# A change to a kernel

A Trainium2 kernel in raw Bass. Each change is traced through the code before it is run; then its result is given, and at the end why.

## The inputs

From the reference program:

~~~python
kernel_name = 'mk_hybrid_d1_jaxref_r8_8c681b'
~~~

The reference program's inputs, by name, type and shape:

~~~text
L0_attn_a_x: float32 [16, 256, 128]
L0_attn_a_gamma: float32 [1, 1, 128]
L0_attn_a_beta: float32 [1, 1, 128]
L0_attn_a_w_qkv: float32 [128, 384]
L0_attn_a_w_out: float32 [128, 128]
L0_attn_a_b_out: float32 [128]
L0_attn_b_w_qkv: float32 [384, 128]
L0_attn_b_b_qkv: float32 [384]
L0_attn_b_w_o: float32 [128, 128]
L0_attn_b_b_o: float32 [128]
L0_attn_b_w_iq: float32 [256, 128]
L0_attn_b_b_iq: float32 [256]
L0_attn_b_w_ik: float32 [64, 128]
L0_attn_b_b_ik: float32 [64]
L0_attn_b_w_iw: float32 [4, 128]
L0_attn_b_b_iw: float32 [4]
L0_ffn_Wr: float32 [128, 8]
L0_ffn_br: float32 [8]
L0_ffn_W1: float32 [8, 128, 512]
L0_ffn_b1: float32 [8, 512]
L0_ffn_W2: float32 [8, 512, 128]
L0_ffn_b2: float32 [8, 128]
~~~

## The kernel

This version passes the check below. Parts that the changes do not touch are left out, as marked.

~~~python
from contextlib import ExitStack
import numpy as np
import concourse.bass as bass
from concourse import mybir
F32 = mybir.dt.float32
BF16 = mybir.dt.bfloat16
I32 = mybir.dt.int32
U32 = mybir.dt.uint32
ALU = mybir.AluOpType
ACT = mybir.ActivationFunctionType
AX = mybir.AxisListType
P = 128
B, S, D = 16, 256, 128
C = S // P
T = B * C
TOKENS = B * S
HEADS, DIM_HEAD = 4, 32
IDX_HEADS, IDX_DIM, TOP_K = 4, 64, 32
E, F = 8, 512
FC = F // P
NT = T + E - 1
RAISED = {0: (1,), 1: (2, 3), 2: (4,), 3: (5,), 4: (6,), 5: (7,)}
SHIFTED = {0: (0,), 1: (1,), 2: (2, 3), 3: (4,), 4: (5,), 5: (6,), 6: (7,)}
TURN, HEAD = 8, 8
LIST, EXPERTS = 32, 20
TE_LEN = 48
EARLY = 24
EPS = 1e-5
ROW = 2 * D + 1
NEG = -3.0e38
KEEP_SLOTS, KEEP_ROUTE, KEEP_RANK, KEEP_GATHER, KEEP_STATS, KEEP_START = 22, 28, 8, 44, 14, 12
AHEAD = (3, 8)
MAGIC = 1.5 * 2.0**30
W1_AT, B1_AT, B2_AT, W2_AT = 0, F, F + FC, F + FC + D
W1_LEN, W_LEN = W2_AT, W2_AT + F
CONSTS = [("ident", P), ("blocks", P), ("ones", P), ("below", P), ("cos", S), ("sin", S), ("jth", TE_LEN),
          ("down", E), ("keep", E * T), ("step", E), ("part", 1)]
FIRST = 3 * P
CONST_AT, CONST_LEN = {}, 0
for _name, _len in CONSTS:
    CONST_AT[_name] = (CONST_LEN, CONST_LEN + _len)
    CONST_LEN += _len
def constant_table():
    half = D // 2
    inv = (1.0 / 10000.0 ** (np.arange(half, dtype=np.float32) / np.float32(half))).astype(np.float32)
    ang = (np.arange(S, dtype=np.float32)[:, None] * inv[None, :]).astype(np.float32)
    cos, sin = np.cos(ang).T, np.sin(ang).T
    rows = np.arange(P)
    t = {
        "ident": np.eye(P),
        "blocks": rows[:, None] // DIM_HEAD == rows[None, :] // DIM_HEAD,
        "below": np.where(rows[:, None] < rows[None, :], 0.0, -1.0),
        "ones": np.ones((P, P)),
        "cos": np.concatenate([cos, cos]),
        "sin": np.concatenate([-sin, sin]),
        "jth": np.broadcast_to(np.arange(TE_LEN) * P, (P, TE_LEN)),
        "down": np.broadcast_to(E - np.arange(E), (P, E)),
        "keep": np.broadcast_to(np.arange(E * T) % T != 0, (P, E * T)),
        "step": np.broadcast_to(np.arange(E) * P, (P, E)),
        "part": rows[:, None],
    }
    return np.concatenate([np.asarray(t[n], np.float32).reshape(P, -1) for n, _ in CONSTS], axis=1)
class Step:
    def __init__(self, base, unroll=1, turn=0):
        self.base, self.unroll, self.turn = base, unroll, turn
    def item(self, lag):
        return self.base - lag + self.unroll * self.turn
    def slot(self, lag, ring):
        return (self.base - lag) % ring
    def lap(self, lag, ring):
        return (self.base - lag) // ring + self.unroll // ring * self.turn
    def on(self, lag, items):
        return not isinstance(self.turn, int) or 0 <= self.base - lag < items
def steps(eng, items, lag, head, unroll, ahead=0):
    turns = (items - ahead - head) // unroll
    for s in range(head):
        yield Step(s)
    with eng.Fori(0, turns) as turn:
        for k in range(unroll):
            yield Step(head + k, unroll, turn)
    for s in range(head + turns * unroll, items + lag):
        yield Step(s)
def after(eng, sem, count):
    if not isinstance(count, int) or count > 0:
        eng.wait_ge(sem, count)
def alone(eng, sem, count, passed):
    if isinstance(count, int):
        after(eng, sem, count)
    else:
        eng.wait_ge(sem, count)
        eng.sem_inc(passed, 1)
def build(nc, x, w_attn, w_idx, w_experts, b1_cols, b2, w_router, cols, b_out, b_o, b_iw, b_r, consts, out):
    with ExitStack() as ctx:
        def sb(name, shape, dt=F32):
            return ctx.enter_context(nc.sbuf_tensor(name, shape, dt))
        def sem(name):
            return ctx.enter_context(nc.semaphore(name))
        def sems(name, n):
            return [sem(f"{name}{i}") for i in range(n)]
        bank = [ctx.enter_context(nc.psum_tensor(f"bank{i}", [P, 512], F32)) for i in range(8)]
        rows_dram = [nc.dram_tensor(f"rows{i}", [TOKENS, ROW], F32, kind="Internal").ap() for i in range(2)]
        x2_dram = nc.dram_tensor("x2", [TOKENS, D], F32, kind="Internal").ap()
        X = sb("X", [P, T, D])
        cst = sb("cst", [P, CONST_LEN])
        WE = sb("WE", [P, E, W_LEN])
        WA = sb("WA", [P, 4 * D])
        WR = sb("WR", [P, E])
        COL = sb("COL", [P, 10])
        WB = sb("WB", [P, 10 * D])
        WVO = sb("WVO", [P, D])
        bout_bc = sb("bout_bc", [P, D])
        bo_bc = sb("bo_bc", [P, D])
        bv_bc = sb("bv_bc", [P, D])
        bv_rep = sb("bv_rep", [P, P])
        biw_bc = sb("biw_bc", [P, IDX_HEADS])
        br_bc = sb("br_bc", [P, E])
        zero = sb("zero", [P, 1])
        exp0 = sb("exp0", [P, 1])
        far = sb("far", [P, 1])
        mhalf = sb("mhalf", [P, 2, T // 4])
        eps = sb("eps", [P, 2 * C])
        xf = [sb(f"xf{i}", [P, C, D]) for i in range(2)]
        xfT = [sb(f"xfT{i}", [P, S]) for i in range(2)]
        stat3 = sb("stat3", [P, C, 6])
        mv3 = [sb(f"mv3_{i}", [P, C, 2]) for i in range(2)]
        vpe3 = sb("vpe3", [P, C])
        rs3 = [sb(f"rs3_{i}", [P, C]) for i in range(2)]
        logits = sb("logits", [P, T, E])
        def const(name):
            a, b = CONST_AT[name]
            return cst[:, a:b]
        ident, ones = const("ident"), const("ones")
        mv1 = sb("mv1", [P, T, 2])
        stat1 = sb("stat1", [P, T, 6])
        v1 = sb("v1", [P, 2, T])
        r1 = sb("r1", [P, 2, T])
        xs = sb("xs", [P, 2, T])
        xa = [sb(f"xa{i}", [P, C, D]) for i in range(2)]
        xaT = [sb(f"xaT{i}", [P, S]) for i in range(4)]
        kneg = [sb(f"kneg{i}", [P, 1]) for i in range(2)]
        ekT = [sb(f"ekT{i}", [P, S]) for i in range(2)]
# ... lines 142 to 158 left out
        pb = sb("pb", [P, E])
        slot_tab = sb("slot_tab", [P, P, T], BF16)
        tile_tab = sb("tile_tab", [P, T, T], BF16)
        col128 = sb("col128", [P, T], BF16)
        tile_of = sb("tile_of", [P, T], BF16)
        place = sb("place", [P, T], BF16)
        oneh_slot = sb("oneh_slot", [P, P, T], BF16)
        is_tile = sb("is_tile", [P, T, T], BF16)
        oneh_tile = sb("oneh_tile", [P, 2, T, T], BF16)
# ... lines 168 to 179 left out
        G_RING = 4
# ... lines 181 to 222 left out
        for n in "ab":
            tails.append({k: sem(f"{n}t_{k}") for k in
                          ("x", "st", "xf", "T", "xfT", "R", "lg") + (("mv", "ve", "rs") if n == "a" else ())} | {
                          "store": sems(f"{n}t_store", 2), "rest": sem(f"{n}t_rest")})
        rt = {k: sem(f"r_{k}") for k in ("v", "sub", "exp", "exp0", "gate", "rank", "tot", "tab", "tiles", "part", "col", "slots",
                                        "inv", "idx", "te", "mask")}
        ffns = [{k: sem(f"f{n}_{k}") for k in
# ... lines 230 to 235 left out
        def xrows(dram, b, lo, hi):
            return dram[bass.ds(b * S, S), lo:hi].rearrange("(c p) d -> p c d", p=P)
        def tiles(b):
            return bass.ds(b * C, C)
        def late(b):
            return bank[2] if isinstance(b, int) and b >= B - 3 and b % 2 else bank[6]
        def loaded(engine, table, at, count, top):
            _, values = nc.values_load_multi_w_load_instructions(
                table[0:1, bass.ds(at, count)], engines=(engine,), min_val=0, max_val=top,
                skip_runtime_bounds_check_because="they were clamped when they were written")
            return values
        def incidences(eng, lag):
            yield from (Step(s) for s in range(NT + lag))
        def opens(st, lag):
            return st.base <= T and ((st.base - HEAD) % TURN == 0 or st.base == lag or st.base == T)
        block = ctx.enter_context(nc.Block())
        @block.sync
        def _(sp):
# ... lines 254 to 272 left out
            def store_rows(n, st, lag, x_of):
                t, dram = tails[n], rows_dram[n]
                b, r = st.item(lag), st.slot(lag, 2)
                sp.wait_ge(t["xf"], b + 1)
                sp.dma_start(xrows(dram, b, 0, D), xf[r][:, :, :]).then_inc(t["store"][r], 16)
                sp.wait_ge(t["x"], b + 1)
                sp.dma_start(xrows(dram, b, D, 2 * D), x_of(b, r)).then_inc(t["store"][r], 16)
            def store_gates(n):
                for k, (lo, hi) in enumerate(((0, EARLY), (EARLY, T))):
                    sp.wait_ge(rt["gate"], 2 * n + k + 1)
                    sp.dma_start(rows_dram[n][lo * P:hi * P, 2 * D:ROW].rearrange("(c p) d -> p c d", p=P),
                                 gate[:, lo:hi].unsqueeze(2), allow_slow_non_contiguous=True).then_inc(tails[n]["rest"], 16)
            for st in steps(sp, B, 0, 4, 2):
                store_rows(0, st, 0, lambda b, r: X[:, tiles(b), :])
# ... lines 287 to 298 left out
        def _(pool):
# ... lines 300 to 302 left out
            pool.memset(mhalf[:, :, :], -0.5).then_inc(c_half, 1)
            pool.iota(slot_tab[:, :, :], [[-1, P], [0, T]], base=-1, channel_multiplier=0,
                      allow_small_or_imprecise_dtypes=True).then_inc(rt["tab"], 1)
            pool.iota(tile_tab[:, :, :], [[1, T], [0, T]], base=0, channel_multiplier=0,
# ... lines 307 to 311 left out
            def deviations(g, lo=0, hi=per):
                cs = slice(g * per + lo, g * per + hi)
                pool.wait_ge(a_var, g + 1)
                pool.tensor_tensor(r1[:, :, cs], v1[:, :, cs], mhalf[:, :, lo:hi], ALU.pow).then_inc(a_pow, 1)
            deviations(0, 0, C)
            deviations(0, C)
            def rstd(t, vpe, mv, rs, b, r):
                pool.wait_ge(t["mv"], b + 1)
                after(pool, t["rs"], b)
                pool.tensor_tensor(vpe[:, :], mv[r][:, :, 1], eps[:, 0:C], ALU.add).then_inc(t["ve"], 1)
                pool.wait_ge(t["ve"], b + 1)
                after(pool, t["xf"] if "xf" in t else t["xb"], b - 1)
                pool.tensor_tensor(rs[r][:, :], vpe[:, :], mhalf[:, 0, 0:C], ALU.pow).then_inc(t["rs"], 1)
            for st in steps(pool, B, 3, 7, 4, ahead=1):
                for g in RAISED.get(st.base, ()):
                    deviations(g)
                if st.on(1, B):
# ... lines 329 to 331 left out
                    pool.tensor_tensor(xres[r][:, :, :], xres[r][:, :, :],
                                       bout_bc[:, :].unsqueeze(1).to_broadcast([P, C, D]), ALU.add).then_inc(a_xres, 1)
                if st.on(3, B):
                    rstd(tails[0], vpe3, mv3, rs3, st.item(3), st.slot(3, 2))
# ... lines 336 to 357 left out
            def gather_x(b):
                r = b % 2
                after(pool, b_["x"][r], 16 * C * (b // 2))
                for c in range(C):
                    t = b * C + c
                    pool.indirect_dma_start(X[:, t, :], None, x2_dram,
                                            bass.IndirectOffsetOnAxis(ap=pidx[:, t:t + 1], axis=0)
                                            ).then_inc(b_["x"][r], 16)
            def inverse_std(u):
                r = u % 2
                lo, hi = (0 if u + 2 < B else C), (2 * C if u >= 2 else C)
                pool.wait_ge(b_["mv"], u + 3)
                after(pool, b_["xb"], min(u + 1, B))
                after(pool, tails[1]["xf"], u - 3)
                pool.tensor_tensor(vpe2[r][:, lo:hi], mv2[r][:, lo:hi, 1], eps[:, lo:hi], ALU.add).then_inc(b_["ve"], 1)
                pool.wait_ge(b_["ve"], u + 3)
                pool.tensor_tensor(rs2[r][:, lo:hi], vpe2[r][:, lo:hi], mhalf[:, 0, lo:hi], ALU.pow).then_inc(b_["rs"], 1)
            def add_heads(b, r, c):
                pool.wait_ge(b_["prt"], C * b + c + 1)
                after(pool, b_["s1"], C * (b - 1))
                pool.tensor_tensor(head_sum[r][:, c, :], part[r][:, c, 0, :], part[r][:, c, 1, :],
                                   ALU.add).then_inc(b_["hs"], 1)
# ... lines 380 to 387 left out
            for s in range(B + 2):
                b, r = s, s % 2
                if b < B:
                    after(pool, tails[1]["xf"], b - 2)
                    pool.wait_ge(b_["pje"], 8 * b + 7)
                    pool.tensor_tensor(qk[r][:, 0:2, :], qk[r][:, 0:2, :], const("cos").unsqueeze(1).to_broadcast([P, 2, S]),
                                       ALU.mult).then_inc(b_["rp"], 1)
                    pool.tensor_tensor(qk[r][:, 2:4, :], qk[r][:, 2:4, :], const("sin").unsqueeze(1).to_broadcast([P, 2, S]),
                                       ALU.mult).then_inc(b_["rp"], 1)
                    add_heads(b, r, 0)
                    pool.wait_ge(b_["rp"], 2 * (b + 1))
                    after(pool, b_["S"], C * (b - 1))
                    pool.tensor_tensor(qr[r][:, :, :], qk[r][:, 0:2, :], qk[r][:, 2:4, :], ALU.add).then_inc(b_["qr"], 1)
                    add_heads(b, r, 1)
                inverse_std(s)
                if b + 3 < B:
                    gather_x(b + 3)
                if b < B:
                    after(pool, tails[1]["xf"], b - 1)
                    pool.wait_ge(b_["xb"], b + 1)
                    pool.tensor_tensor(X[:, b * C:(b + 1) * C, :], X[:, b * C:(b + 1) * C, :],
                                       bo_bc[:, :].unsqueeze(1).to_broadcast([P, C, D]), ALU.add).then_inc(b_["xo"], 1)
            experts_pool(1)
        @block.tensor
        def _(pe):
            def router(n, b, r, where, spare=0):
                t = tails[n]
                pe.wait_ge(t["xfT"], b + 1)
                after(pe, t["lg"], b - spare)
                for c in range(C):
                    mm = pe.matmul(where[:, c * E:(c + 1) * E], xfT[r][:, c * P:(c + 1) * P], WR[:, :], start=True, stop=True)
                mm.then_inc(t["R"], 1)
            def keep_clock(count, where):
                for i in range(count):
                    pe.transpose(where, ident, ident)
            def turn_xf(n, b, r, where, spare=0):
                t = tails[n]
                pe.wait_ge(t["xf"], b + 1)
                after(pe, t["xfT"], b - spare)
                after(pe, t["lg"], b - spare)
                for c in range(C):
                    mm = pe.transpose(where[:, c * P:(c + 1) * P], xf[r][:, c, :], ident)
                mm.then_inc(t["T"], 1)
            pe.wait_ge(ld_c, 48)
            keep_clock(KEEP_START, bank[7][:, 0:P])
            for st in steps(pe, B, 6, 7, 4, ahead=1):
                b, r = st.item(0), st.slot(0, 2)
                if st.on(0, B):
                    pe.wait_ge(a_xa, b + 1)
                    after(pe, a_xaT, b)
                    for c in range(C):
                        mm = pe.transpose(bank[2][:, c * P:(c + 1) * P], xa[r][:, c, :], ident)
                    mm.then_inc(a_T, 1)
                if st.on(1, B):
                    p, q = st.item(1), st.slot(1, 2)
                    pe.wait_ge(a_exp, p + 1)
                    after(pe, a_ek, p)
                    for c in range(C):
                        mm = pe.transpose(bank[5][:, c * P:(c + 1) * P], ekT[q][:, c * P:(c + 1) * P], ident)
                    mm.then_inc(a_ekT, 1)
                if st.on(2, B):
                    p, q = st.item(2), st.slot(2, 2)
                    pe.wait_ge(a_cm, p + 1)
                    pe.matmul(bank[3][:, D:2 * D], cm[q][:, :], WA[:, 3 * D:4 * D], start=True, stop=True).then_inc(a_G, 1)
                if st.base == 6:
                    pe.wait_ge(ld_w, 64)
                if st.base >= B + 2:
                    if st.on(5, B):
                        keep_clock(3, bank[1][:, 0:P])
                        turn_xf(0, st.item(5), st.slot(5, 2), late(st.item(5)), 1)
                if st.on(6, B):
                    router(0, st.item(6), st.slot(6, 2), late(st.item(6))[:, S:S + C * E],
                           int(st.base >= B + 4))
                if st.on(0, B):
                    k = st.slot(0, 4)
                    pe.wait_ge(a_xaT, b + 1)
                    after(pe, a_exp, b)
                    pe.matmul(bank[0][:, 0:S], WA[:, D:2 * D], xaT[k][:, :], start=True, stop=True).then_inc(a_K, 1)
                    after(pe, a_va, b)
                    for c in range(C):
                        mm = pe.matmul(bank[1][:, c * D:(c + 1) * D], xaT[k][:, c * P:(c + 1) * P],
                                       WA[:, 2 * D:3 * D], start=True, stop=True)
                    mm.then_inc(a_V, 1)
                if st.on(2, B):
                    p, q = st.item(2), st.slot(2, 2)
                    pe.wait_ge(a_Gs, p + 1)
                    after(pe, a_Hs, p)
                    pe.matmul(bank[7][:, 0:D], WA[:, 0:D], Gs[q][:, :], start=True, stop=True).then_inc(a_H, 1)
                if st.on(5, B) and st.base < B + 2:
                    turn_xf(0, st.item(5), st.slot(5, 2), bank[6])
                if st.on(1, B):
                    p, q = st.item(1), st.slot(1, 2)
                    pe.wait_ge(a_ek, p + 1)
                    pe.wait_ge(a_va, p + 1)
                    after(pe, a_Gs, p)
                    for c in range(C):
                        mm = pe.matmul(bank[3][:, 0:D], va[q][:, c, :], ek[q][:, c, :], start=(c == 0), stop=(c == C - 1))
                    mm.then_inc(a_ctx, 1)
                if st.on(2, B):
                    p, q = st.item(2), st.slot(2, 2)
                    pe.wait_ge(a_Hs, p + 1)
                    after(pe, tails[0]["x"], p)
                    for c in range(C):
                        mm = pe.matmul(bank[4][:, c * D:(c + 1) * D], xaT[st.slot(2, 4)][:, c * P:(c + 1) * P], Hs[q][:, :],
                                       start=True, stop=True)
                    mm.then_inc(a_out, 1)
            def route_tensor(n):
                keep_clock(KEEP_RANK, bank[1][:, 0:P])
                pe.wait_ge(rt["rank"], n + 1)
                pe.matmul(bank[0][:, 0:E], const("below"), incl[:, :, T - 1], start=True, stop=True)
                pe.matmul(bank[0][:, E:2 * E], ones, incl[:, :, T - 1], start=True, stop=True).then_inc(rt["tot"], 1)
                if n == 0:
                    pe.wait_ge(ld_wb, 48)
                    pe.wait_ge(b_["row"], 1)
                    pe.matmul(bank[3][:, 0:D], bv_rep[:, :], WB[:, 7 * D:8 * D], start=True, stop=True)
                    pe.matmul(bank[4][:, 0:D], WB[:, 8 * D:9 * D], WB[:, 7 * D:8 * D], start=True, stop=True).then_inc(b_["wvo"], 1)
                keep_clock(KEEP_SLOTS, bank[2][:, 0:P])
                pe.wait_ge(rt["part"], n + 1)
                pe.wait_ge(rt["col"], n + 1)
                for c in range(T):
                    if c % (T // 2) == 0:
                        pe.wait_ge(rt["slots"], 2 * n + c // (T // 2) + 1)
                    mm = pe.matmul(bank[1][:, 0:2 * T].rearrange("p (a j) -> p a j", a=2), oneh_slot[:, :, c],
                                   oneh_tile[:, :, :, c], start=(c == 0), stop=(c == T - 1))
                mm.then_inc(rt["inv"], 1)
                keep_clock(KEEP_ROUTE, bank[2][:, 0:P])
            def experts_tensor(n):
                f = ffns[n]
                pe.wait_ge(rt["te"], n + 1)
                for s in range(NT + 2):
                    st = Step(s)
                    if s == 0:
                        tile = loaded(mybir.EngineType.PE, ti, 0, LIST, T - 1)
                        expert = loaded(mybir.EngineType.PE, te, 0, EXPERTS, E - 1)
                    if s - 1 == LIST:
                        tile = loaded(mybir.EngineType.PE, ti, LIST, NT - LIST, T - 1)
                    if s - 2 == EXPERTS:
                        expert = loaded(mybir.EngineType.PE, te, EXPERTS, NT - EXPERTS, E - 1)
                    if st.on(0, T):
                        j, r = st.item(0), st.slot(0, 2)
                        g = st.slot(0, G_RING)
                        pe.wait_ge(f["g"][g], 16 * (st.lap(0, G_RING) + 1))
                        after(pe, f["xgT"], j - 1)
                        pe.transpose(bank[6 + r][:, 0:P], xg[:, j, 0:D], ident).then_inc(f["T"], 1)
                    if st.on(1, NT):
                        j, r = st.item(1), st.slot(1, 2)
                        pe.wait_ge(f["xgT"], min(j + 1, T))
                        pe.wait_ge(f["w1"], j + 1)
                        after(pe, f["hA"], 2 * (j - 1))
                        after(pe, f["hV"], 2 * (j - 1))
                        moving = xgT[:, bass.ds(tile[(s - 1) % LIST], 1), :].rearrange("p a d -> p (a d)")
                        for k in range(FC):
                            mm = pe.matmul(bank[r + 2 * (k // 2)][:, k % 2 * P:(k % 2 + 1) * P],
                                           w1[st.slot(1, 4)][:, k * P:(k + 1) * P], moving, start=True, stop=True)
                            if k % 2:
                                mm.then_inc(f["H"], 1)
                    if st.on(2, NT):
                        j, r = st.item(2), st.slot(2, 2)
                        pe.wait_ge(f["hA"], 2 * (j + 1))
                        pe.wait_ge(f["hV"], 2 * (j + 1))
                        after(pe, f["yb"], j - 1)
                        for k in range(FC):
                            mm = pe.matmul(bank[4 + r][:, 0:D], hT[r][:, k, :],
                                           WE[:, bass.ds(expert[(s - 2) % EXPERTS], 1), W2_AT + k * D:W2_AT + (k + 1) * D
                                              ].rearrange("p a d -> p (a d)"), start=(k == 0), stop=(k == FC - 1))
                        mm.then_inc(f["Y"], 1)
            route_tensor(0)
            experts_tensor(0)
            pe.wait_ge(ffns[0]["y"], NT)
            pe.wait_ge(b_["vo"], 2)
            keep_clock(KEEP_GATHER, bank[4][:, 0:P])
            pe.wait_ge(b_["x"][0], 16 * C)
            keep_clock(KEEP_STATS, bank[4][:, 0:P])
            def turn_rows(b, r):
                pe.wait_ge(b_["xb"], b + 1)
                for c in range(C):
                    mm = pe.transpose(bank[4][:, c * P:(c + 1) * P], xb[r][:, c, :], ident)
                mm.then_inc(b_["T"], 1)
            turn_rows(0, 0)
            for st in (Step(s) for s in range(B + 4)):
                def project(pair):
                    b, r = st.item(0), st.slot(0, 2)
                    after(pe, b_["pje"], 8 * b + 2 * (pair - 1))
                    for i in (2 * pair, 2 * pair + 1):
                        to = bank[2 + pair % 2][:, i % 2 * S:(i % 2 + 1) * S]
                        if i < 7:
                            mm = pe.matmul(to, WB[:, i * D:(i + 1) * D], xbT[r][:, :], start=True, stop=True)
                        else:
                            for c in range(C):
                                mm = pe.matmul(to[:, c * D:(c + 1) * D], xbT[r][:, c * P:(c + 1) * P], WVO[:, :],
                                               start=True, stop=True)
                    mm.then_inc(b_["pj"], 1)
                def turn_probabilities(b, r, c):
                    pe.wait_ge(b_["exp"], C * b + c + 1)
                    for k in range(C):
                        mm = pe.transpose(bank[4][:, c * S + k * P:c * S + (k + 1) * P], pr[r][:, c, k * P:(k + 1) * P], ident)
                    return mm
                def index_scores(c):
                    b, r = st.item(0), st.slot(0, 2)
                    for h in range(IDX_HEADS):
                        lo = IDX_DIM * (h % 2)
                        if h < 2:
                            after(pe, b_["rel"], 2 * (C * b + c - 1) + h + 1)
                        mm = pe.matmul(bank[h % 2][:, h // 2 * S:(h // 2 + 1) * S],
                                       iq[r][lo:lo + IDX_DIM, h // 2, c * P:(c + 1) * P], ik[r][lo:lo + IDX_DIM, :],
                                       start=True, stop=True)
                        if h >= 2:
                            mm.then_inc(b_["idx"], 1)
                if st.on(4, B):
                    after(pe, tails[1]["x"], min(st.item(3) + 1, B) if st.base >= B else st.item(3) + 1)
                    router(1, st.item(4), st.slot(4, 2), bank[7][:, S:S + C * E])
                if st.on(0, B):
                    pe.wait_ge(b_["xbT"], st.item(0) + 1)
                    project(0)
                    project(1)
                    project(2)
                if st.base == B + 1:
                    keep_clock(10, bank[2][:, 0:P])
                if st.on(2, B):
                    b, r = st.item(2), st.slot(2, 2)
                    after(pe, b_["prT"], b)
                if st.on(0, B):
                    project(3)
                if st.on(2, B):
                    turn_probabilities(b, r, 0)
                    turn_probabilities(b, r, 1).then_inc(b_["PT"], 1)
                if st.on(0, B):
                    b, r = st.item(0), st.slot(0, 2)
                    after(pe, tails[1]["xfT"], b - 3)
                    for c in range(C):
                        mm = pe.matmul(bank[5][:, S + c * IDX_HEADS:S + (c + 1) * IDX_HEADS], xbT[r][:, c * P:(c + 1) * P],
                                       WB[:, 9 * D:9 * D + IDX_HEADS], start=True, stop=True)
# ... lines 620 to 653 left out
            def xf_out(n, b, r, where):
                t = tails[n]
                act.wait_ge(t["T"], b + 1)
                after(act, t["R"], b - 1)
                act.activation(xfT[r][:, :], where, ACT.Copy).then_inc(t["xfT"], 1)
            def logits_out(n, b, where):
                t = tails[n]
                act.wait_ge(t["R"], b + 1)
                act.activation(logits[:, tiles(b), :], where.rearrange("p (c e) -> p c e", c=C), ACT.Copy).then_inc(t["lg"], 1)
            def route_exp(n, k):
                lo, hi = ((0, EARLY), (EARLY, T))[k]
                act.wait_ge(rt["sub"], 2 * n + k + 1)
                act.activation(r_b[:, lo:hi, :], r_a[:, lo:hi, :], ACT.Exp).then_inc(rt["exp"], 1)
# ... lines 667 to 716 left out
            def route_scalar(n):
                if n == 0:
                    act.wait_ge(b_["wvo"], 1)
                    act.activation(bv_bc[:, :], bank[3][:, 0:D], ACT.Copy).then_inc(b_["row"], 1)
                    act.activation(WVO[:, :], bank[4][:, 0:D], ACT.Copy).then_inc(b_["vo"], 1)
                act.wait_ge(rt["tiles"], n + 1)
                act.activation(oneh_tile[:, 0, :, :], is_tile[:, :, :], ACT.Copy, scale=const("part")).then_inc(rt["part"], 1)
# ... lines 724 to 729 left out
                def copy_weights(j):
                    if j % LIST == 0:
                        expert[:] = loaded(mybir.EngineType.Activation, te, j, min(LIST, NT - j), E - 1)
                    after(act, f["y"], j - 3)
                    act.activation(w1[j % 4][:, :], WE[:, bass.ds(expert[j % LIST], 1), 0:W1_LEN
                                                       ].rearrange("p a w -> p (a w)"), ACT.Copy).then_inc(f["w1"], 1)
# ... lines 736 to 758 left out
            def normalise_b(st, lag):
                b, r = st.item(lag), st.slot(lag, 2)
                act.wait_ge(b_["nb"], b + 1)
                after(act, b_["T"], b - 1)
                for c in range(C):
                    at = bass.ds(b * C + c, 1)
                    ins = act.activation(xb[r][:, c, :], X[:, at, :].rearrange("p a d -> p (a d)"), ACT.Identity,
                                         scale=rs2[r][:, c:c + 1], bias=nb[r][:, c:c + 1])
                ins.then_inc(b_["xb"], 1)
            def turned(b, r):
                act.wait_ge(b_["T"], b + 1)
                after(act, b_["idx"], 2 * C * (b - 1))
                act.activation(xbT[r][:, :], bank[4][:, 0:S], ACT.Copy).then_inc(b_["xbT"], 1)
# ... lines 772 to 775 left out
                def projected(pair, which=(0, 1)):
                    act.wait_ge(b_["pj"], 5 * b + pair + 1)
                    for i in (2 * pair + w for w in which):
                        src = bank[2 + pair % 2][:, i % 2 * S:(i % 2 + 1) * S]
                        if i == 3:
                            after(act, b_["qr"], b - 1)
                        if i < 7:
                            dst = iq[r][:, i, :] if i < 2 else ik[r][:, :] if i == 2 else qk[r][:, (0, 2, 1, 3)[i - 3], :]
                            act.activation(dst, src, ACT.Identity, bias=COL[:, 2 + i:3 + i]).then_inc(b_["pje"], 1)
                        else:
                            after(act, b_["PV"], C * (b - 2))
                            act.activation(vb[st.slot(0, 3)][:, :, :], src.rearrange("p (c d) -> p c d", c=C), ACT.Copy).then_inc(b_["pje"], 1)
# ... lines 788 to 843 left out
        def _(dve):
            def stats(t, x_of, stat, mv, b, r, free, count):
                spread(t, x_of, stat)
                aggregate(t, stat, mv, b, r, free, count)
            def spread(t, x_of, stat):
                for c in range(C):
                    ins = dve.bn_stats(stat[:, c, :], x_of(c))
                ins.then_inc(t["st"], 1)
            def aggregate(t, stat, mv, b, r, free, count):
                alone(dve, t["st"], b + 1, passed["dve"])
                alone(dve, free, count, passed["dve"])
                for c in range(C):
                    ins = dve.bn_aggr(mv[r][:, c, :], stat[:, c, :])
                ins.then_inc(t["mv"], 1)
            def normalise(t, key, x_of, dst, mv, rs, b, r):
                dve.wait_ge(t["rs"], b + 1)
                dve.wait_ge(t["mv"], b + 1)
                for c in range(C):
                    ins = dve.tensor_scalar(dst[:, c, :], x_of(c), mv[r][:, c, 0:1], rs[r][:, c:c + 1],
                                            ALU.subtract, ALU.mult)
                ins.then_inc(t[key], 1)
            def one_tile(b, c):
                return X[:, bass.ds(b * C + c, 1), :].rearrange("p a d -> p (a d)")
            per = T // 8
            def coefficients(g):
                cs = slice(g * per, (g + 1) * per)
                dve.wait_ge(a_pow, g + 2)
                dve.tensor_scalar(xs[:, 0, cs], r1[:, 0, cs], 1.0, None, ALU.add)
                dve.scalar_tensor_tensor(xs[:, 1, cs], mv1[:, cs, 0], -1.0, r1[:, 0, cs], ALU.mult, ALU.mult).then_inc(a_coef, 1)
            def variances(g):
                cs = slice(g * per, (g + 1) * per)
                dve.wait_ge(ld_x[g // 2], 16)
                for c in range(g * per, (g + 1) * per):
# ... lines 877 to 882 left out
                dve.wait_ge(a_stat, 2 * g + 2)
                dve.tensor_scalar(v1[:, 0, cs], mv1[:, cs, 1], EPS, None, ALU.add)
                dve.tensor_scalar(v1[:, 1, cs], mv1[:, cs, 1], 1.0 + EPS, EPS * EPS, ALU.mult, ALU.add).then_inc(a_var, 1)
            def twice_normal(b, r):
                after(dve, a_T, b - 1)
                for c in range(C):
                    at = bass.ds(b * C + c, 1)
                    ins = dve.tensor_scalar(xa[r][:, c, :], one_tile(b, c), mv1[:, at, 0], r1[:, 1, at],
                                            ALU.subtract, ALU.mult)
                ins.then_inc(a_xa, 1)
            links = [0]
            def link(ins):
                links[0] += 1
                ins.then_inc(rt["v"], 1)
                dve.wait_ge(rt["v"], links[0])
            v = lambda k: r_m[:, k, :]
            def route_differences(n, k):
                lo, hi = ((0, EARLY), (EARLY, T))[k]
                every = lambda a: a[:, lo:hi].unsqueeze(2).to_broadcast([P, hi - lo, E])
                dve.wait_ge(tails[n]["lg"], hi // C)
                link(dve.tensor_tensor(r_a[:, lo:hi, :], logits[:, lo:hi, :],
                                       br_bc[:, :].unsqueeze(1).to_broadcast([P, hi - lo, E]), ALU.add))
                link(dve.tensor_reduce(v(0)[:, lo:hi], r_a[:, lo:hi, :], AX.X, ALU.max))
                dve.tensor_tensor(r_a[:, lo:hi, :], r_a[:, lo:hi, :], every(v(0)), ALU.subtract).then_inc(rt["sub"], 1)
            def route_choices(n, k):
                lo, hi = ((0, EARLY), (EARLY, T))[k]
                every = lambda a: a[:, lo:hi].unsqueeze(2).to_broadcast([P, hi - lo, E])
                dve.wait_ge(rt["exp"], 2 * n + k + 1)
                link(dve.scalar_tensor_tensor(r_c[:, lo:hi, :], r_b[:, lo:hi, :], exp0[:, :],
                                              const("down").unsqueeze(1).to_broadcast([P, hi - lo, E]), ALU.is_equal, ALU.mult))
                link(dve.tensor_reduce(v(1)[:, lo:hi], r_c[:, lo:hi, :], AX.X, ALU.max))
                link(dve.tensor_tensor(oh[:, :, lo:hi].rearrange("p e t -> p t e"), r_c[:, lo:hi, :], every(v(1)), ALU.is_equal))
            def route_gates(n, k):
                lo, hi = ((0, EARLY), (EARLY, T))[k]
                link(dve.tensor_reduce(v(2)[:, lo:hi], r_b[:, lo:hi, :], AX.X, ALU.add))
                after(dve, tails[0]["rest"], 32 * n)
                dve.reciprocal(gate[:, lo:hi], v(2)[:, lo:hi]).then_inc(rt["gate"], 1)
            variances(0)
            dve.wait_ge(a_pow, 1)
            twice_normal(0, 0)
            dve.wait_ge(ld_c, 48)
            for st in steps(dve, B, 4, 7, 4, ahead=1):
                b, r = st.item(0), st.slot(0, 2)
                if st.base == 0:
                    variances(1)
                for g in SHIFTED.get(st.base, ()):
                    coefficients(g)
                if st.on(2, B):
                    p, q = st.item(2), st.slot(2, 2)
                    dve.wait_ge(a_exp, p + 1)
                    after(dve, a_Gs, p - 1)
                    dve.reciprocal(einv[q][:, :], esum[st.slot(2, 4)][:, :]).then_inc(a_einv, 1)
                if st.on(3, B):
                    n, m = st.item(3), st.slot(3, 2)
                    alone(dve, tails[0]["x"], n + 1, passed["dve"])
                    alone(dve, tails[0]["mv"], n, passed["dve"])
                    spread(tails[0], lambda c: one_tile(n, c), stat3)
                if st.on(2, B):
                    dve.wait_ge(a_G, p + 1)
                    dve.wait_ge(a_einv, p + 1)
                    after(dve, a_H, p - 1)
                    dve.tensor_scalar(Gs[q][:, :], bank[3][:, D:2 * D], einv[q][:, :], float(DIM_HEAD) ** -0.5,
                                      ALU.mult, ALU.mult).then_inc(a_Gs, 1)
                if st.on(3, B):
                    aggregate(tails[0], stat3, mv3, n, m, tails[0]["xf"], n - 1)
                if st.on(0, B):
                    dve.wait_ge(a_K, b + 1)
                    after(dve, a_exp, b - 1)
                    dve.tensor_reduce(kneg[r][:, :], bank[0][:, 0:S], AX.X, ALU.max, negate=True).then_inc(a_kneg, 1)
                if st.on(-1, B):
                    twice_normal(st.item(-1), st.slot(-1, 2))
                if st.base == 0:
                    variances(2)
                    variances(3)
                if st.on(4, B):
                    n, m = st.item(4), st.slot(4, 2)
                    after(dve, tails[0]["store"][m], 32 * st.lap(4, 2))
                    after(dve, tails[0]["T"], n - 1)
                    normalise(tails[0], "xf", lambda c: one_tile(n, c), xf[m], mv3, rs3, n, m)
                if st.on(1, B):
                    p, q = st.item(1), st.slot(1, 2)
                    dve.wait_ge(a_ctx, p + 1)
                    after(dve, a_G, p - 1)
                    dve.tensor_tensor(cm[q][:, :], bank[3][:, 0:D], const("blocks"), ALU.mult).then_inc(a_cm, 1)
                if st.base == 1:
                    variances(4)
                if st.base == B + 1:
                    dve.wait_ge(ld_wb, 48)
                    dve.wait_ge(rt["exp0"], 1)
                    route_differences(0, 0)
                if st.on(2, B):
                    p, q = st.item(2), st.slot(2, 2)
                    dve.wait_ge(a_out, p + 1)
                    dve.wait_ge(a_xres, p + 1)
                    dve.tensor_tensor(X[:, tiles(p), :], bank[4][:, 0:S].rearrange("p (c d) -> p c d", c=C),
                                      xres[q][:, :, :], ALU.add).then_inc(tails[0]["x"], 1)
                if st.base in (2, 3, 4):
                    variances(st.base + 3)
            def route_vector(n):
                route_differences(n, 1)
                route_choices(n, 1)
                dve.tensor_tensor_scan(incl[:, :, :].rearrange("p e t -> p (e t)"), const("keep"),
                                       oh[:, :, :].rearrange("p e t -> p (e t)"), 0.0, ALU.mult, ALU.add).then_inc(rt["rank"], 1)
                route_gates(n, 1)
                over_t = lambda a: a.unsqueeze(2).to_broadcast([P, E, T])
                dve.wait_ge(rt["tot"], n + 1)
                link(dve.tensor_tensor_scan(cum[:, :], ones[:, 0:E], bank[0][:, E:2 * E], 0.0, ALU.mult, ALU.add))
                link(dve.tensor_tensor(pb[:, :], cum[:, :], bank[0][:, 0:E], ALU.add))
                link(dve.tensor_tensor(rr[:, :, :], incl[:, :, :], over_t(pb[:, :]), ALU.add))
                link(dve.tensor_tensor(rr[:, :, :], rr[:, :, :], oh[:, :, :], ALU.mult))
                link(dve.tensor_reduce(v(3), rr[:, :, :].rearrange("p e t -> p t e"), AX.X, ALU.add))
                link(dve.tensor_scalar(v(4), v(3), -(P / 2 + 0.5), MAGIC, ALU.add, ALU.add))
                link(dve.tensor_scalar(tile_of[:, :], v(4), MAGIC, 1.0 / P, ALU.subtract, ALU.mult))
                if n == 0:
                    dve.wait_ge(rt["tab"], 4)
                dve.tensor_tensor(is_tile[:, :, :], tile_tab[:, :, :], tile_of[:, :].unsqueeze(1).to_broadcast([P, T, T]),
                                  ALU.is_equal).then_inc(rt["tiles"], 1)
                link(dve.scalar_tensor_tensor(place[:, :], v(4), MAGIC, v(3), ALU.subtract, ALU.subtract))
                dve.wait_ge(rt["tiles"], n + 1)
                dve.tensor_tensor(oneh_tile[:, 1, :, :], is_tile[:, :, :], col128[:, :].unsqueeze(1).to_broadcast([P, T, T]),
                                  ALU.mult).then_inc(rt["col"], 1)
                for g in range(2):
                    cs = slice(g * T // 2, (g + 1) * T // 2)
                    dve.tensor_tensor(oneh_slot[:, :, cs], slot_tab[:, :, cs], place[:, cs].unsqueeze(1).to_broadcast([P, P, T // 2]),
                                      ALU.is_equal).then_inc(rt["slots"], 1)
                first = lambda a: a.unsqueeze(1).to_broadcast([P, TE_LEN, E - 1])
                last = lambda a: a.unsqueeze(2).to_broadcast([P, TE_LEN, E - 1])
                link(dve.tensor_scalar(edge[:, :], cum[:, :], -(P / 2 - 0.5), MAGIC, ALU.add, ALU.add))
                link(dve.tensor_scalar(edge[:, :], edge[:, :], MAGIC - P, float(TOKENS), ALU.subtract, ALU.min))
                link(dve.tensor_tensor(edge[:, :], edge[:, :], const("step"), ALU.add))
                link(dve.tensor_tensor(after_e[:, :, :], last(const("jth")), first(edge[:, 0:E - 1]), ALU.is_ge))
                link(dve.tensor_reduce(te_f[:, :], after_e[:, :, :], AX.X, ALU.add))
                link(dve.scalar_tensor_tensor(ti_f[:, :], const("jth"), 1.0 / P, te_f[:, :], ALU.mult, ALU.subtract))
                dve.tensor_copy(te[:, :], te_f[0:1, :])
                dve.tensor_scalar(ti[:, :], ti_f[0:1, :], float(T - 1), None, ALU.min).then_inc(rt["te"], 1)
                dve.wait_ge(rt["inv"], n + 1)
                link(dve.tensor_reduce(idxf[:, :], bank[1][:, 0:2 * T].rearrange("p (a j) -> p j a", a=2), AX.X, ALU.add))
                dve.tensor_copy(gidx[:, :], idxf[:, :]).then_inc(rt["idx"], 1)
                link(dve.tensor_scalar(slot_f[:, :], ti_f[:, :], float(P), const("part"), ALU.mult, ALU.add))
                link(dve.tensor_tensor(after_e[:, :, :], last(slot_f[:, :]), first(cum[:, 0:E - 1]), ALU.is_ge))
                link(dve.tensor_reduce(es_f[:, :], after_e[:, :, :], AX.X, ALU.add))
                dve.tensor_tensor(mine[:, :], es_f[:, :], te_f[:, :], ALU.is_equal).then_inc(rt["mask"], 1)
                if n == 0:
                    dve.tensor_scalar(pidx[:, :], v(3), -1.0, None, ALU.add).then_inc(rt["mask"], 1)
            def experts_vector(n):
                f = ffns[n]
                dve.wait_ge(rt["mask"], 2 * n + (2 if n == 0 else 1))
                dve.wait_ge(rt["te"], n + 1)
                tile = loaded(mybir.EngineType.DVE, ti, 0, LIST, T - 1)
                for st in incidences(dve, 2):
                    s = st.base
                    if s - 2 == LIST:
                        tile = loaded(mybir.EngineType.DVE, ti, s - 2, min(LIST, NT - (s - 2)), T - 1)
                    if st.on(2, NT):
                        j, r = st.item(2), st.slot(2, 2)
                        at = bass.ds(tile[(s - 2) % LIST], 1)
                        dve.wait_ge(f["H"], 2 * (j + 1))
                        after(dve, f["y"], j - 1)
                        dve.tensor_tensor(gm[r][:, :], xg[:, at, 2 * D:ROW].rearrange("p a d -> p (a d)"),
                                          mine[:, bass.ds(j, 1)], ALU.mult).then_inc(f["gm"], 1)
                    if st.on(1, NT):
                        j, r = st.item(1), st.slot(1, 2)
                        dve.wait_ge(f["w1"], j + 1)
                        dve.wait_ge(f["H"], 2 * (j + 1))
                        after(dve, f["Y"], j - 1)
                        for k in range(FC // 2, FC):
                            dve.tensor_scalar(hT[r][:, k, :], bank[2 + r][:, k % 2 * P:(k % 2 + 1) * P],
                                              w1[st.slot(1, 4)][:, B1_AT + k:B1_AT + k + 1], 0.0,
                                              ALU.add, ALU.max).then_inc(f["hV"], 1)
                    if st.on(2, NT):
                        j, r = st.item(2), st.slot(2, 2)
                        dve.wait_ge(f["Y"], j + 1)
                        dve.tensor_tensor(yb[r][:, :], bank[4 + r][:, 0:D], w1[st.slot(2, 4)][:, B2_AT:B2_AT + D],
                                          ALU.add).then_inc(f["yb"], 1)
                        dve.wait_ge(f["gm"], j + 1)
                        dve.wait_ge(f["yb"], j + 1)
                        after(dve, f["y"], j)
                        acc = xg[:, at, D:2 * D].rearrange("p a d -> p (a d)")
                        dve.scalar_tensor_tensor(acc, yb[r][:, :], gm[r][:, :], acc, ALU.mult, ALU.add).then_inc(f["y"], 1)
            route_choices(0, 0)
            route_gates(0, 0)
            route_vector(0)
            experts_vector(0)
            scale = float(D) ** -0.5
            def spread_x2(st):
                b, r = st.item(-2), st.slot(-2, 2)
                alone(dve, b_["x"][r], 16 * C * (st.lap(-2, 2) + 1), passed["dve"])
                alone(dve, b_["mv"], b, passed["dve"])
                for c in range(C):
                    dve.bn_stats(stat2[:, c, :], one_tile(b, c)).then_inc(b_["st"], 1)
            def spread_x3(st):
                b = st.item(2)
                alone(dve, tails[1]["x"], b + 1, passed["dve"])
                for c in range(C):
                    dve.bn_stats(stat2[:, C + c, :], one_tile(b, c)).then_inc(tails[1]["st"], 1)
            def aggregate_both(st):
                u, r = st.item(0), st.slot(0, 2)
                after(dve, tails[1]["xf"], u - 3)
                if st.on(-2, B):
                    alone(dve, b_["st"], C * (u + 3), passed["dve"])
                if st.on(2, B):
                    alone(dve, tails[1]["st"], C * (u - 1), passed["dve"])
                for c in range(2 * C):
                    if st.on(-2, B) if c < C else st.on(2, B):
                        ins = dve.bn_aggr(mv2[r][:, c, :], stat2[:, c, :])
                ins.then_inc(b_["mv"], 1)
            def shifts(st, lag):
                b, r = st.item(lag), st.slot(lag, 2)
                dve.wait_ge(b_["rs"], b + 1)
                after(dve, b_["xb"], b - 1)
                dve.scalar_tensor_tensor(nb[r][:, :], mv2[r][:, 0:C, 0], -1.0, rs2[r][:, 0:C],
                                         ALU.mult, ALU.mult).then_inc(b_["nb"], 1)
            def index_weights(b, r):
                dve.wait_ge(b_["pj"], 5 * (b + 1))
                dve.tensor_tensor(iw[r][:, :, :], bank[5][:, S:S + C * IDX_HEADS].rearrange("p (c h) -> p c h", c=C),
                                  biw_bc[:, :].unsqueeze(1).to_broadcast([P, C, IDX_HEADS]), ALU.add).then_inc(b_["iwe"], 1)
            def attended(st):
                b, r = st.item(2), st.slot(2, 2)
                dve.wait_ge(b_["exp"], C * (b + 1))
                after(dve, tails[1]["x"], b)
                dve.reciprocal(pinv[:, :], psm[r][:, :]).then_inc(b_["pinv"], 1)
                dve.wait_ge(b_["pinv"], b + 1)
                dve.wait_ge(b_["PV"], C * (b + 1))
                dve.wait_ge(b_["xo"], b + 1)
                for c in range(C):
                    ins = dve.scalar_tensor_tensor(one_tile(b, c), bank[7][:, c * D:(c + 1) * D], pinv[:, c:c + 1],
                                                   one_tile(b, c), ALU.mult, ALU.add)
                ins.then_inc(tails[1]["x"], 1)
            def xf_b(st):
                b, r = st.item(3), st.slot(3, 2)
                after(dve, tails[1]["T"], b - 1)
                after(dve, tails[1]["store"][r], 32 * st.lap(3, 2))
                dve.wait_ge(b_["rs"], b + 5)
                u = (st.base - 1) % 2
                for c in range(C):
                    ins = dve.tensor_scalar(xf[r][:, c, :], one_tile(b, c), mv2[u][:, C + c, 0:1], rs2[u][:, C + c:C + c + 1],
                                            ALU.subtract, ALU.mult)
                ins.then_inc(tails[1]["xf"], 1)
# ... lines 1121 to 1126 left out
                def add_third(b, r, c):
                    dve.wait_ge(b_["hs"], C * b + c + 1)
                    dve.scalar_tensor_tensor(wk[r][:, c, :], rel[r][:, c, 2, :], iw[r][:, c, 2:3], head_sum[r][:, c, :],
                                             ALU.mult, ALU.add).then_inc(b_["s1"], 1)
                def add_fourth(c):
                    dve.wait_ge(b_["s1"], C * b + c + 1)
                    dve.scalar_tensor_tensor(wk[r][:, c, :], rel[r][:, c, 3, :], iw[r][:, c, 3:4], wk[r][:, c, :],
                                             ALU.mult, ALU.add).then_inc(b_["wk"], 1)
                def mask_logits(c):
                    alone(dve, b_["pen"], C * p + c + 1, passed["dve"])
                    alone(dve, b_["S"], C * (p + 1), passed["dve"])
                    alone(dve, b_["PT"], p - 1, passed["dve"])
                    dve.tensor_tensor_reduce(lg[q][:, c, :], bank[6][:, c * S:(c + 1) * S], pen[:, c, :], -scale, 3.0e38,
                                             ALU.add, ALU.min, lmin[q][:, c:c + 1]).then_inc(b_["ttr"], 1)
# ... lines 1141 to 1187 left out
def kernel(**inputs):
# ... lines 1189 to 1191 left out
    def row(v):
        return np.ascontiguousarray(v).reshape(1, -1)
# ... lines 1194 to 1225 left out
    aps = {k: nc.dram_tensor(k, v.shape, mybir.dt.from_np(v.dtype), kind="ExternalInput").ap() for k, v in arrays.items()}
    out = nc.dram_tensor("out", (TOKENS, D), F32, kind="ExternalOutput").ap()
# ... lines 1228 to 1231 left out
~~~

## The check

Each version is built for the chip and then run in the instruction-level simulator with its race detector on. The run must end, and the outputs must be finite and agree with the reference within bounds. A version can fail by a data race, a semaphore race, a deadlock, NaN or inf, wrong values, a read of memory that it has not written, or a refusal by the build. The simulator fills memory that was never written with NaN and refuses most reads of bytes that still belong to an earlier tile.

## Change 1, to the kernel above

~~~diff
--- before.py
+++ after.py
@@ -28,7 +28,7 @@
 EPS = 1e-5
 ROW = 2 * D + 1
 NEG = -3.0e38
-KEEP_SLOTS, KEEP_ROUTE, KEEP_RANK, KEEP_GATHER, KEEP_STATS, KEEP_START = 22, 28, 8, 44, 14, 12
+KEEP_SLOTS, KEEP_ROUTE, KEEP_RANK, KEEP_GATHER, KEEP_STATS, KEEP_START = 18, 28, 8, 44, 14, 12
 AHEAD = (3, 8)
 MAGIC = 1.5 * 2.0**30
 W1_AT, B1_AT, B2_AT, W2_AT = 0, F, F + FC, F + FC + D
@@ -505,8 +505,8 @@
                 pe.wait_ge(rt["part"], n + 1)
                 pe.wait_ge(rt["col"], n + 1)
                 for c in range(T):
-                    if c % (T // 2) == 0:
-                        pe.wait_ge(rt["slots"], 2 * n + c // (T // 2) + 1)
+                    if c % (T // 4) == 0:
+                        pe.wait_ge(rt["slots"], 4 * n + c // (T // 4) + 1)
                     mm = pe.matmul(bank[1][:, 0:2 * T].rearrange("p (a j) -> p a j", a=2), oneh_slot[:, :, c],
                                    oneh_tile[:, :, :, c], start=(c == 0), stop=(c == T - 1))
                 mm.then_inc(rt["inv"], 1)
@@ -1001,9 +1001,9 @@
                 dve.wait_ge(rt["tiles"], n + 1)
                 dve.tensor_tensor(oneh_tile[:, 1, :, :], is_tile[:, :, :], col128[:, :].unsqueeze(1).to_broadcast([P, T, T]),
                                   ALU.mult).then_inc(rt["col"], 1)
-                for g in range(2):
-                    cs = slice(g * T // 2, (g + 1) * T // 2)
-                    dve.tensor_tensor(oneh_slot[:, :, cs], slot_tab[:, :, cs], place[:, cs].unsqueeze(1).to_broadcast([P, P, T // 2]),
+                for g in range(4):
+                    cs = slice(g * T // 4, (g + 1) * T // 4)
+                    dve.tensor_tensor(oneh_slot[:, :, cs], slot_tab[:, :, cs], place[:, cs].unsqueeze(1).to_broadcast([P, P, T // 4]),
                                       ALU.is_equal).then_inc(rt["slots"], 1)
                 first = lambda a: a.unsqueeze(1).to_broadcast([P, TE_LEN, E - 1])
                 last = lambda a: a.unsqueeze(2).to_broadcast([P, TE_LEN, E - 1])
~~~

### Trace

1. The diff, hunk by hunk.
   - Hunk 1: `KEEP_SLOTS` goes from 22 to 18. It is the number of clock-keeping transposes into `bank[2][:, 0:P]` in `route_tensor`.
   - Hunk 2: in `route_tensor`, PE waits on `rt["slots"]` at every `T // 4` columns with target `4 * n + c // (T // 4) + 1`. It concerns reads of `oneh_slot[:, :, c]` and accumulation in bank 1.
   - Hunk 3: in `route_vector`, DVE writes `oneh_slot` in four column slices instead of two, reading `slot_tab` and `place`, with one increment of `rt["slots"]` per slice.

2. Hunk 1. `keep_clock(KEEP_SLOTS, bank[2][:, 0:P])` runs after the `wait_ge(rt["rank"], n + 1)` and before the waits on `part` and `col`. Does any later step rely on 22 of them for ordering? The matmuls that follow have explicit waits on `part`, `col` and `slots`. Could bank 2 still have a reader? For n=0, `late(b)` puts logits there for odd late batches. `rank` follows `route_differences(0, 1)`, which waits `tails[n]["lg"]` at `hi // C` = 16, so every logits copy is complete, and each xfT copy precedes its router matmul. Fewer transposes write the same bytes, so this opens no new access. The results are never read. Closed by the `lg` wait.

3. Hunk 3, arithmetic. T = B*C = 32. `g * T // 4` evaluates as (g*32)//4, giving slices 0:8, 8:16, 16:24, 24:32. All 32 columns are covered once, with no overlap. The broadcast is `[P, P, T // 4]` = [128, 128, 8], equal to `slot_tab[:, :, cs]` at [128, 128, 8] and to the output. `place[:, cs]` is [128, 8], unsqueezed to [128, 1, 8]. The shapes agree.

4. Operand legality. All three are bf16 SBUF tensors. Slices start at byte offsets 0, 16, 32, 48 of each 64-byte run, so they are aligned to the 2-byte element, as the Trainium skill's SBUF page asks. The partition dimension stays dim 0, with two free dimensions. No new memory is taken.

5. Who writes the inputs? `place` is written inside `link(...)`, which increments `rt["v"]` and waits for that count before the loop, so all four slices read finished data. `slot_tab` comes from the Pool iota that increments `rt["tab"]`; DVE waited `rt["tab"]` at 4 when n == 0. The partly left-out setup holds the remaining `tab` increments, but the slice reads fall within the columns read formerly. The four outputs are disjoint, so no DVE write of one depends on another.

6. Hunk 2, n=0. `c % 8 == 0` at c = 0, 8, 16, 24, with targets 1, 2, 3, 4. At c=0 the wait is 1, posted by the completion of slice 0:8. Matmuls 0..7 read only those columns. At c=8 the wait is 2, matched by slice 8:16. At c=24 the wait is 4, the last increment; c=31 reads column 31 in slice 24:32. Columns and counts pair exactly.

7. n=1. Targets are 5, 6, 7, 8; the increments continue from 4 to 8. Can an n=0 increment meet an n=1 wait? Only four exist in n=0, below 5. All increments come from DVE, whose queue is strict FIFO, so value k means slices up to k. A total of 8 is reached and all waits can be met.

8. Overwrite hazard: does DVE rewrite `oneh_slot` for n=1 while PE reads n=0's? DVE passes `dve.wait_ge(rt["inv"], n + 1)` in `route_vector(0)`; `inv` is incremented by the final matmul c=31, and matmuls complete in program order. Every n=0 read is finished before the n=1 writes.

9. While PE reads column c of slice g, DVE writes slice g+1. Those bytes interleave in 64-byte rows but are distinct: column 7 is bytes 14–15, slice 1 starts at byte 16. An exact byte comparison finds no overlap.

10. Does the extra waiting split the accumulation? `start=(c == 0)` and `stop=(c == T - 1)` remain. PE issues nothing else between the 32 matmuls, and waits do not touch PSUM. DVE reads `bank[1]` only after `inv`. The earlier `keep_clock` writes to bank 1 precede on the same engine. The group stays intact.

11. Deadlock. Does DVE need PE between the slices? The loop has no wait, and the later `inv` wait comes after all four increments. PE's `part` wait depends on ACT after `tiles`, which DVE posts before the loop. No cycle.

12. Other users of `rt["slots"]`: the printed lines show only the PE wait. `beside`, `experts_pool` and `experts_scalar` are partly left out, so an old-count wait there cannot be excluded, but none is shown.

13. Weighing. No fault was found. The riskiest new access is PE's read of `oneh_slot[:, :, 8]` after only the second increment, closed by `wait_ge(rt["slots"], 4 * n + c // (T // 4) + 1)` against the four-slice loop. The forecast is that the version passes, with the same one-hot values and the same summation order.

Verdict before the run: it passes the check (chance of passing: 96 in 100).

### Result

The version passed the check. It also gave the right result on a Trainium2 chip.

## Why change 1 passed

A near version failed with a data race:

~~~text
RaceCondition: Single-core race (core 0)
READ(oneh_slot) without proper synchronization with prior op WRITE(oneh_slot) which is DVE instruction #333, but this READ is only synchronized with DVE instructions through #332.
Prior Instruction I-10970 : DVE TensorTensor out=[dt.bfloat16@oneh_slot_set+8:[[4096, 128], [32, 128], [1, 8]]] in=[dt.bfloat16@slot_tab_set+8:[[4096, 128], [32, 128], [1, 8]], dt.bfloat16@place_set+8:[[32, 128], [0, 128], [1, 8]]] op=AluOpType.is_equal  update:S[r_slots]++1
[cut]
~~~

From that version to this one:

~~~diff
--- before.py
+++ after.py
@@ -29,5 +29,5 @@
 ROW = 2 * D + 1
 NEG = -3.0e38
-KEEP_SLOTS, KEEP_ROUTE, KEEP_RANK, KEEP_GATHER, KEEP_STATS, KEEP_START = 22, 28, 8, 44, 14, 12
+KEEP_SLOTS, KEEP_ROUTE, KEEP_RANK, KEEP_GATHER, KEEP_STATS, KEEP_START = 18, 28, 8, 44, 14, 12
 AHEAD = (3, 8)
 MAGIC = 1.5 * 2.0**30
@@ -506,5 +506,5 @@
                 pe.wait_ge(rt["col"], n + 1)
                 for c in range(T):
-                    if c % (T // 2) == 0:
+                    if c % (T // 4) == 0:
                         pe.wait_ge(rt["slots"], 4 * n + c // (T // 4) + 1)
                     mm = pe.matmul(bank[1][:, 0:2 * T].rearrange("p (a j) -> p a j", a=2), oneh_slot[:, :, c],
~~~

The weak place is PE reading a column of `oneh_slot` before DVE's slice holding it has completed. `route_vector` now writes columns 0:8, 8:16, 16:24 and 24:32, one `rt["slots"]` increment each. PE waits at c = 0, 8, 16, 24 for `4 * n + c // (T // 4) + 1`: 1, 2, 3, 4 for n = 0 and 5 to 8 for n = 1. Each wait therefore covers the slice about to be read.

The near version kept `if c % (T // 2) == 0:` over the same target. It waited at c = 0 for 1 and at c = 16 for 3, so columns 8 to 15 were read with only the first slice covered. The message names the writer at `oneh_slot_set+8` with count 8, the second slice, and says the read is synchronized through #332 but not #333. By the same count columns 24 to 31 lacked the fourth increment; no message shown names that pair. The other differing line, `KEEP_SLOTS`, only changes the number of filler transposes and orders nothing.

The deciding rule, that a read on another engine must be synchronized with its writer, here by a wait covering that slice's increment, comes from the message and the code; the skill's overview page agrees that engines synchronize only through semaphores.

The trace in hindsight. The forecast was right. Step 6 decided it, pairing targets 1, 2, 3, 4 with the four slices; step 7 carried the count to 5 through 8, and step 8 closed the rewrite through `inv`. 

Step 5 left some `tab` increments to unprinted lines, and step 12 left open an old-count wait on `rt["slots"]` in the parts not shown. The pass shows no race or hang from either in the simulator, and the separate chip run gave the right result. Step 2 argued only n = 0 for the bank 2 transposes; for n = 1 it gave no closing line, and the pass shows no race there.

To carry over. When a producer's slices are split more finely, check both the wait's target and the condition that decides how often it runs: each slice needs a wait covering its increment before its first column is read.
